# A change to a kernel

A Trainium2 kernel in raw Bass. Each change is traced through the code before it is run; then its result is given, and at the end why.

## The inputs

From the reference program:

~~~python
kernel_name = 'mk_xattn_ffn_d1_seqx_r4_ef2cb3'
~~~

The reference program's inputs, by name, type and shape:

~~~text
x: float32 [16, 256, 512]
fside_S2_0: float32 [256]
ctx_2048: float32 [16, 256, 512]
L0_xattn_k: float32 [32, 512]
L0_ffn_gate_w: float32 [64, 512]
L0_ffn_gate_up_proj: float32 [64, 512, 384]
L0_ffn_down_proj: float32 [64, 192, 512]
L0_ffn_shared_gate_w: float32 [384, 512]
L0_ffn_shared_up_w: float32 [384, 512]
L0_ffn_shared_down_w: float32 [512, 384]
~~~

## The kernel

This version passes the check below. Parts that the changes do not touch are left out, as marked.

~~~python
from contextlib import ExitStack
import numpy as np
import concourse.bass as bass
from concourse import mybir
F32 = mybir.dt.float32
F32R = mybir.dt.float32r
BF16 = mybir.dt.bfloat16
I32 = mybir.dt.int32
U32 = mybir.dt.uint32
ALU = mybir.AluOpType
ACT = mybir.ActivationFunctionType
AX = mybir.AxisListType
P = 128
B, D, L = 16, 256, 512
NH = 8
NT = D // NH
T = B * D
NC = L // P
E, K, CAP = 64, 6, 128
I = 192
SI = 2 * I
IH = I // 2
KVC = B * NH * NH
# ... lines 24 to 30 left out
NW = 4
NG = 8
NY = 4
def build(nc, x, skip, ctx_in, k, gate_w, gate_up, down, sh_gate, sh_up, sh_down,
# ... lines 35 to 37 left out
    filters = nc.dram_tensor("filters", [NT, 3, L + P], F32, kind="Internal").ap()
    with ExitStack() as stack:
        def sb(name, shape, dt=F32):
            return stack.enter_context(nc.sbuf_tensor(name, shape, dt))
        def ps(name, banks=1):
            return stack.enter_context(nc.psum_tensor(name, [P, banks * 512], F32))
        def sem(name):
            return stack.enter_context(nc.semaphore(name))
        sq = sb("sq", [P, 2, P])
        ident, same_b = sq[:, 0, :], sq[:, 1, :]
        ident16 = sb("ident16", [P, P], BF16)
        slot_c = sb("slot_c", [P, 1])
        eps = sb("eps", [P, 1])
        zeros = sb("zeros", [P, LP])
        gate_in = sb("gate_in", [E, L])
        gateT = sb("gateT", [P, NC, E])
        ring = sb("ring", [P, NW, NC * SI + 2 * L])
        stage = sb("stage", [P, NG, LP])
        xt, ct, v, x1 = (stage[:, 2 * n:2 * n + 2, 0:L] for n in range(4))
        gr = sb("gr", [P, 2, L])
# ... lines 58 to 72 stand in the diff
        kparts = [kv[0:NT, 0, part, NC - 1, 0:L + P] for part in range(2)]
        o = sb("o", [P, 2, NC, P])
        xr = sb("xr", [P, 2, L])
        xn = sb("xn", [P, 2, L])
        xT = sb("xT", [P, 2, NC, P])
        mean1, var1, sd1, rs1, nb1 = sb("mean1", [P, 1]), sb("var1", [P, 1]), sb("sd1", [P, 1]), sb("rs1", [P, 1]), sb("nb1", [P, 1])
        st2, mv2, sd2, rs2, nb2 = sb("st2", [P, 6]), sb("mv2", [P, 2]), sb("sd2", [P, 1]), sb("rs2", [P, 1]), sb("nb2", [P, 1])
        m8 = sb("m8", [P, 8])
        sc = sb("sc", [P, E + 2])
        s6 = sb("s6", [P, 8])
        marked = sb("marked", [P, E + 2])
        s8 = sb("s8", [P, 8])
        sc_all = sb("sc_all", [P, NT, E])
        mask = sb("mask", [P, NT, E], BF16)
        sums, rinv = sb("sums", [P, NT]), sb("rinv", [P, NT])
        tok = sb("tok", [P, E])
        idx_i = sb("idx_i", [P, E], I32)
        n_gu, n_d = NC * 2 * SI, SI // P * L
        sh_gu = split[:, 0:2 * n_gu].rearrange("p (a c n) -> p a c n", a=2, c=NC)
        sh_d = split[:, 2 * n_gu:2 * (n_gu + n_d)].rearrange("p (a c n) -> p a c n", a=2, c=SI // P)
        at = 2 * (n_gu + n_d)
        xTs = split[:, at:at + 4 * L].rearrange("p (s a c n) -> p s a c n", s=2, a=2, c=NC)
        hTs = split[:, at + 4 * L:at + 4 * L + 4 * SI].rearrange("p (s a c n) -> p s a c n", s=2, a=2, c=SI // P)
        c_d = split[0:IH, 0:8 * L].rearrange("p (s a c n) -> p s a c n", s=2, a=2, c=2)
        sg = vT[:].rearrange("p s c n -> p s (c n)")[:, :, 0:SI]
        hid = cT[:].rearrange("p s c n -> p s (c n)")[:, :, 0:SI]
        y = o[:].rearrange("p s c n -> p s (c n)")
        place = z[:].rearrange("p s n -> p (s n)")
        firsts, both, chosen = w[:, 1, 0:CAP], w[0:E, 1, 0:2 * CAP], w[0:E, 0, 0:CAP]
        xg = [stage[:, g, :] for g in range(NG)]
        eo = [y[:, 0, :], y[:, 1, :], w[:, 0, :], w[:, 1, :]]
        YY = [ps(f"Y{n}", 2) for n in range(2)]
        Y = [YY[n // 2][:, n % 2 * 512:(n % 2 + 1) * 512] for n in range(4)]
        TA, TB, OT, DX = ps("TA"), ps("TB"), ps("OT"), ps("DX")
        DN = [OT, DX]
        k_in, consts_in, small_in = sem("k_in"), sem("consts_in"), sem("small_in")
        gate_w_in, sh_gu_in, sh_down_in = sem("gate_w_in"), sem("sh_gu_in"), sem("sh_down_in")
        dve_setup, k_turned, k_high, k_low, filters_out, pads_out = sem("dve_setup"), sem("k_turned"), sem("k_high"), sem("k_low"), sem("filters_out"), sem("pads_out")
        dve_turn, pool_turn = sem("dve_turn"), sem("pool_turn")
        w_ps, w_sb = sem("w_ps"), sem("w_sb")
        tile_in, filter_in, g_ready = [sem("tile_in0"), sem("tile_in1")], sem("filter_in"), sem("g_ready")
# ... lines 114 to 125 stand in the diff
        max_ready, sc_ready, s8_ready = sem("max_ready"), sem("sc_ready"), sem("s8_ready")
        sc_kept, s6_ready = sem("sc_kept"), sem("s6_ready")
        sc_setup, marked_ready, mask_ready = sem("sc_setup"), sem("marked_ready"), sem("mask_ready")
        exp_ready, sums_ready, rinv_ready = sem("exp_ready"), sem("sums_ready"), sem("rinv_ready")
        prob_ready, prob_out, order_in = sem("prob_ready"), sem("prob_out"), sem("order_in")
        place_ps, place_sb, first_ready, first_cut = sem("place_ps"), sem("place_sb"), sem("first_ready"), sem("first_cut")
        half_in, chosen_ready, chosen_cut, chosen_ps = sem("half_in"), sem("chosen_ready"), sem("chosen_cut"), sem("chosen_ps")
        pad_ready, tok_ready = sem("pad_ready"), sem("tok_ready")
        b_xn_in, b_x1_in = [sem("b_xn_in0"), sem("b_xn_in1")], [sem("b_x1_in0"), sem("b_x1_in1")]
        b_xT_ps, b_xT_sb, gate_ps, up_ps = sem("b_xT_ps"), sem("b_xT_sb"), sem("gate_ps"), sem("up_ps")
        b_silu, b_hid, b_hT_ps, b_hT_sb, b_down = sem("b_silu"), sem("b_hid"), sem("b_hT_ps"), sem("b_hT_sb"), sem("b_down")
        y_ready, y_out = sem("y_ready"), [sem("y_out0"), sem("y_out1")]
        idx_ready = sem("idx_ready")
        weights_in = [sem(f"weights_in{r}") for r in range(NW)]
        gathered = [sem(f"gathered{r}") for r in range(NG)]
        c_xT_ps, c_xT_sb, c_gu, c_silu = sem("c_xT_ps"), sem("c_xT_sb"), sem("c_gu"), sem("c_silu")
        c_hid, c_hT_ps, c_hT_sb, c_down = sem("c_hid"), sem("c_hT_ps"), sem("c_hT_sb"), sem("c_down")
        c_hT_lo, c_d_high, c_d_low = sem("c_hT_lo"), sem("c_d_high"), sem("c_d_low")
        eo_ready, added = sem("eo_ready"), sem("added")
        def rows(dram, h):
            return dram.rearrange("(b h i) l -> h b i l", b=B, i=NH)[h]
        def landed(n, s, each):
            return (n - s) * (each // 2) + each
        def among(n, *numbers):
            return isinstance(n, int) and n in numbers
        x_f = x.rearrange("b d l -> (b d) l")
        c_f = ctx_in.rearrange("b d l -> (b d) l")
        skip_v = skip.rearrange("(h i) -> h i", i=NH)
        n_up = SI // P
        def weights(sp, e, r):
            sp.dma_start(ring[:, r, 0:NC * SI],
                         gate_up[e].rearrange("(p c) n -> p (c n)", p=P)).then_inc(weights_in[r], 16)
            sp.dma_start(ring[0:IH, r, NC * SI:],
                         down[e].rearrange("(p c) n -> p (c n)", p=IH)).then_inc(weights_in[r], 16)
        turn_bank = [TB, DX, TB, TB, Y[0], Y[1], TB, Y[2], Y[3], TB, Y[3]]
        n_turn = 2 * NC + n_up
        def shared_part(n):
            if n < 2 * NC:
                c, g = n // 2, n % 2
                return sh_gu[:, :, c, g * SI:(g + 1) * SI], turn_bank[n][:, 0:SI]
            return sh_d[:, :, n - 2 * NC, :], turn_bank[n][:, :]
        block = stack.enter_context(nc.Block())
        @block.sync
        def _(sp):
            def load_rows(h, s):
                sp.dma_start(xt[:, s, :], rows(x_f, h)).then_inc(tile_in[s], 16)
                sp.dma_start(ct[:, s, :], rows(c_f, h)).then_inc(tile_in[s], 16)
            def load_filter(h):
                parts, whole = filters[h, 0, 0:L], filters[h, 2, L - P:L]
                sp.dma_start(gr[:], bass.AP(parts.tensor, parts.offset, [[1, P], [L + P, 2], [1, L]])).then_inc(filter_in, 16)
# ... lines 176 to 182 stand in the diff
            sp.dma_start(gate_in[:], gate_w).then_inc(gate_w_in, 16)
            load_skip(0, 0)
            load_skip(1, 1)
            sp.wait_ge(k_high, 1)
            sp.wait_ge(k_low, 1)
            for part in range(2):
                sp.dma_start(filters[:, part, :], kparts[part].bitcast(F32)).then_inc(filters_out, 16)
            sp.dma_start(filters[:, 2, :], kpad).then_inc(filters_out, 16)
            load_rows(1, 1)
            sp.dma_start(slot_c[:], c_slot).then_inc(small_in, 16)
            sp.wait_ge(filters_out, 48)
            load_filter(0)
            sp.wait_ge(dve_setup, 3)
            sp.dma_start(xn_rows[T:T + CAP, :], zeros[:]).then_inc(pads_out, 16)
            sp.dma_start(out[T:T + CAP, :], zeros[:, 0:L]).then_inc(pads_out, 16)
            sp.dma_start(ring[:, 0, 0:n_up * L].rearrange("p (a l) -> p a l", a=n_up),
                         sh_gate.rearrange("(a p) l -> p a l", p=P)).then_inc(sh_gu_in, 16)
            sp.dma_start(ring[:, 1, 0:n_up * L].rearrange("p (a l) -> p a l", a=n_up),
                         sh_up.rearrange("(a p) l -> p a l", p=P)).then_inc(sh_gu_in, 16)
            sp.dma_start(ring[:, 2, 0:NC * SI].rearrange("p (a i) -> p a i", a=NC),
                         sh_down.rearrange("(a p) i -> p a i", p=P)).then_inc(sh_down_in, 16)
            def store(h, s):
                sp.wait_ge(x1_ready, h + 1)
# ... lines 206 to 213 stand in the diff
                if not among(h, NT - 1):
                    sp.wait_ge(g_ready, h + 1)
                    load_filter(h + 1)
                if not among(h, NT - 3, NT - 2, NT - 1):
# ... lines 218 to 224 stand in the diff
            with sp.Fori(0, 13) as i:
                iteration(i * 2 + 3, 1)
                iteration(i * 2 + 4, 0)
            for h in range(NT - 3, NT):
                iteration(h, h % 2)
            def b_load_xn(t, s):
                if among(t, 0, 1):
                    sp.wait_ge(xT_ps, NT - 1 + t)
                    sp.wait_ge(xn_out[s], NT // 2 * 16)
                else:
                    sp.wait_ge(b_xT_ps, t - 1)
                sp.dma_start(xn[:, s, :], rows(xn_rows[0:T, 0:L], t)).then_inc(b_xn_in[s], 16)
            def b_load_x1(t, s):
                sp.wait_ge(x1_out[s], landed(t, s, 16))
                sp.dma_start(xr[:, s, :], rows(x1_rows, t)).then_inc(b_x1_in[s], 16)
            def b_store(t, s):
                sp.wait_ge(y_ready, t + 1)
                sp.dma_start(rows(out[0:T, :], t), y[:, s, :]).then_inc(y_out[s], 16)
# ... lines 243 to 257 left out
            sp.wait_ge(o_done, NC * NT)
# ... lines 259 to 262 left out
            for b in range(B):
                sp.dma_start(xn_rows[b * D:(b + 1) * D, L:].rearrange("(h j) e -> j h e", j=NH),
                             sc_all[b * NH:(b + 1) * NH, :, :]).then_inc(prob_out, 16)
# ... lines 266 to 283 left out
                    sp.wait_ge(c_down, i * NW + r + 1)
                    weights(sp, i * NW + r + NW, r)
        @block.tensor
        def _(pe):
            pe.wait_ge(consts_in, 16)
            pe.wait_ge(gate_w_in, 16)
            for c in range(NC):
                last = pe.transpose(Y[0][:, c * E:(c + 1) * E], gate_in[:, c::NC], ident[0:E, 0:E])
            last.then_inc(w_ps, 1)
            def transposes(h, s):
                pe.wait_ge(v_ready, h + 1)
                for c in range(NC):
                    last = pe.transpose(TA[:, c * P:(c + 1) * P], v[:, s, c * P:(c + 1) * P], ident)
                last.then_inc(vT_ps, 1)
# ... lines 298 to 306 stand in the diff
                    if c == 0:
                        pe.wait_ge(g_ready, h + 1)
                    if c < NC - 1:
                        pe.wait_ge(kv_ready, h * (NC - 1) + c + 1)
                    else:
                        pe.wait_ge(kvp_ready, h * NC + NC)
                    if not (among(h, 0) and c < 2):
                        pe.wait_ge(z_done, u - 1)
                n = slice(half * 512, (half + 1) * 512)
                y = YY[c % 2][:, n]
                for a in range(min(c, NC - 2) + 1):
                    high, low = (toep[:, s, part, (c - a) * P:(c - a + 1) * P] for part in range(2))
                    pe.matmul(y, high, kv[:, s, 0, a, n], start=(a == 0), stop=False)
                    pe.matmul(y, high, kv[:, s, 1, a, n], start=False, stop=False)
                    last = pe.matmul(y, low, kv[:, s, 0, a, n], start=False, stop=(a == c))
                if c == NC - 1:
                    last = pe.matmul(y, toep0[:, s, :], kv3[s][:, n], start=False, stop=True)
# ... lines 324 to 330 stand in the diff
            def turn_xn(h, s):
                pe.wait_ge(xn_ready, h + 1)
                for c in range(NC):
                    last = pe.transpose(TA[:, c * P:(c + 1) * P], xn[:, s, c * P:(c + 1) * P], ident)
                last.then_inc(xT_ps, 1)
            def router(h, s):
                pe.wait_ge(xT_sb, h + 1)
                for c in range(NC):
                    last = pe.matmul(DX[:, 0:E], xT[:, s, c, :], gateT[:, c, :], start=(c == 0), stop=(c == NC - 1))
                last.then_inc(logit_ps, 1)
            def turn_weights(n):
                if n == 0:
# ... lines 343 to 349 stand in the diff
                    pe.wait_ge(z_done, NC * NT)
                else:
                    before = max(m for m in range(n) if turn_bank[m] is turn_bank[n])
                    pe.wait_ge(sh_lo, before + 1)
                if n < 2 * NC:
                    c, g = n // 2, n % 2
                    pe.wait_ge(sh_gu_in, 32)
                    for a in range(n_up):
                        last = pe.transpose(turn_bank[n][:, a * P:(a + 1) * P],
                                            ring[:, g, a * L + c:(a + 1) * L:NC], ident)
                else:
                    a = n - 2 * NC
                    pe.wait_ge(sh_down_in, 16)
                    for c in range(NC):
                        last = pe.transpose(turn_bank[n][:, c * P:(c + 1) * P],
                                            ring[:, 2, c * SI + a * P:c * SI + (a + 1) * P], ident)
                last.then_inc(w_ps, 1)
            def iteration(h, s):
                conv(h, s, 0, 0)
                conv(h, s, 0, 1)
                if not among(h, NT - 1):
                    pe.wait_ge(vT_sb, h + 1)
# ... lines 372 to 378 stand in the diff
                conv(h, s, 1, 0)
                conv(h, s, 1, 1)
                if not among(h, 0):
                    turn_o(h - 1, 1 - s)
                if among(h, NT - 1):
                    turn_weights(1)
                conv(h, s, 2, 0)
                conv(h, s, 2, 1)
                if among(h, NT - 1):
                    turn_weights(2)
                conv(h, s, 3, 0)
                if not among(h, 0):
                    if not among(h, NT - 1):
                        pe.wait_ge(vT_sb, h + 2)
                    turn_xn(h - 1, 1 - s)
                if among(h, NT - 1):
# ... lines 395 to 403 stand in the diff
            pe.wait_ge(w_sb, 1)
            for h in range(3):
                iteration(h, h % 2)
            with pe.Fori(0, 13) as i:
                iteration(i * 2 + 3, 1)
                iteration(i * 2 + 4, 0)
            for h in range(NT - 3, NT):
                iteration(h, h % 2)
            def places(g):
                if g == 0:
                    pe.wait_ge(mask_ready, NT)
                    pe.wait_ge(dve_setup, 4)
                    pe.wait_ge(x1_ready, NT)
                    pe.wait_ge(sc_ready, NT)
# ... lines 418 to 424 left out
            def turn_chosen():
                pe.wait_ge(chosen_ready, NF)
                pe.wait_ge(b_hT_lo, LIST_AT - 1)
                pe.transpose(TB[:, SI:SI + E], chosen, ident[0:E, 0:E]).then_inc(chosen_ps, 1)
            def b_turn(t, s):
                pe.wait_ge(b_xn_in[s], landed(t, s, 16))
# ... lines 431 to 433 left out
            def b_half(t, s, g):
                for c in range(NC):
                    for a, b in ((0, 0), (0, 1), (1, 0)):
                        last = pe.matmul(Y[2 * s + g][:, 0:SI], xTs[:, s, a, c, :], sh_gu[:, b, c, g * SI:(g + 1) * SI],
# ... lines 438 to 482 left out
            pe.wait_ge(sc_ready, NT - 1)
# ... lines 484 to 513 left out
            def c_up(e, s, r, part):
                for c in range(2 * part, 2 * part + 2):
                    last = pe.matmul(Y[s][:, 0:SI], xT[:, s, c, :], ring[:, r, c * SI:(c + 1) * SI],
# ... lines 517 to 557 left out
                c_iteration(e, e % NG, last=(e == E - 1))
            c_turn_hid(E - 1, 1)
            pe.wait_ge(eo_ready, E - 2)
            c_out(E - 1, 1)
        @block.scalar
        def _(act):
            act.wait_ge(k_in, 16)
            act.activation(kpad[:, 0:L], z[0:NT, 0, ::-1], ACT.Copy).then_inc(k_turned, 1)
            act.wait_ge(k_turned, 1)
            act.wait_ge(dve_setup, 1)
            act.activation(kparts[0], kpad, ACT.Copy).then_inc(k_high, 1)
            def minus_mean1(h, s):
                act.wait_ge(tile_in[s], landed(h, s, 32))
                if not among(h, 0):
# ... lines 572 to 578 stand in the diff
                act.activation(v[:, s, :], xt[:, s, :], ACT.Square, bias=mean1[:, 0:1], accum_out=var1[:]).then_inc(ln1_var, 1)
            def sqrt1(h):
                act.wait_ge(ln1_var, h + 1)
                if not among(h, 0):
                    act.wait_ge(ln1_rstd, h)
                act.activation(sd1[:], var1[:], ACT.Sqrt, bias=eps[:, 0:1], scale=1.0 / L).then_inc(ln1_sd, 1)
            def apply1(h, s):
                act.wait_ge(ln1_nb, h + 1)
                act.activation(v[:, s, :], xt[:, s, :], ACT.Identity, bias=nb1[:, 0:1], scale=rs1[:, 0:1]).then_inc(v_ready, 1)
            def filter_blocks(h, s):
                act.wait_ge(filter_in, h * 32 + 32)
                if not among(h, 0, 1):
# ... lines 591 to 601 stand in the diff
                    act.wait_ge(kvp_ready, (h - 1) * NC)
                act.activation(vT[:, s, :, :].rearrange("p c n -> p (c n)"), TA[:, :], ACT.Copy).then_inc(vT_sb, 1)
                act.wait_ge(cT_ps, h + 1)
                if not among(h, 0, 1):
                    act.wait_ge(z_done, (h - 1) * NC)
                act.activation(cT[:, s, :, :].rearrange("p c n -> p (c n)"), TB[:, :], ACT.Copy).then_inc(cT_sb, 1)
            def kv_high_part(h, s, c):
                act.wait_ge(kvp_ready, h * NC + c + 1)
                if not among(h, 0, 1) and c == 0:
                    act.wait_ge(conv_done, (h - 1) * NC)
                act.activation(kv[:, s, 0, c, :], kvp[c], ACT.Copy).then_inc(kv_high, 1)
            def sqrt2(h):
                act.wait_ge(ln2_mv, h + 1)
                act.activation(sd2[:], mv2[:, 1:2], ACT.Sqrt, bias=eps[:, 0:1]).then_inc(ln2_sd, 1)
            def apply2(h, s):
                act.wait_ge(ln2_nb, h + 1)
                if not among(h, 0, 1):
                    act.wait_ge(xn_out[s], landed(h - 2, s, 16))
                act.activation(xn[:, s, :].rearrange("p (c q) -> p c q", c=NC), x1[:, s, :].rearrange("p (q c) -> p c q", c=NC),
                               ACT.Identity, bias=nb2[:, 0:1], scale=rs2[:, 0:1]).then_inc(xn_ready, 1)
            def evacuate_xn(h, s):
# ... lines 623 to 625 left out
                act.activation(xT[:, s, :, :].rearrange("p c n -> p (c n)"), TA[:, :], ACT.Copy).then_inc(xT_sb, 1)
            def keep_scores(h):
                act.wait_ge(sc_ready, h + 1)
                act.activation(sc_all[:, bass.ds(h, 1), :].rearrange("p a e -> p (a e)"), sc[:, 0:E], ACT.Copy).then_inc(sc_kept, 1)
            def experts_mask(h):
                act.wait_ge(marked_ready, h + 1)
                mk = mask[:, bass.ds(h, 1), :].rearrange("p a e -> p (a e)")
                act.activation(mk, marked[:, 0:E], ACT.Relu, scale=1.0 / MARK).then_inc(mask_ready, 1)
            def shared_high(n):
                part, bank = shared_part(n)
                act.wait_ge(w_ps, n + 2)
                if n == 0:
                    act.wait_ge(conv_done, NC * (NT - 1))
                if n == 2 * NC:
                    act.wait_ge(conv_done, NC * NT)
                act.activation(part[:, 0, :], bank, ACT.Copy).then_inc(w_sb, 1)
# ... lines 642 to 648 stand in the diff
                if nxt:
                    evacuate(h + 1, 1 - s)
                else:
                    shared_high(0)
                    shared_high(1)
                if nxt2:
                    minus_mean1(h + 2, s)
                if nxt:
                    kv_high_part(h + 1, 1 - s, 0)
                if nxt2:
                    squares1(h + 2, s)
                if nxt:
                    kv_high_part(h + 1, 1 - s, 1)
                if nxt2:
# ... lines 663 to 670 left out
                if nxt:
# ... lines 672 to 682 left out
            act.activation(gateT[:].rearrange("p c e -> p (c e)"), Y[0][:, 0:NC * E], ACT.Copy).then_inc(w_sb, 1)
# ... lines 684 to 690 left out
            def b_evacuate(t, s):
# ... lines 692 to 694 left out
                act.activation(xTs[:, s, 0, :, :].rearrange("p c n -> p (c n)"), TA[:, :], ACT.Copy).then_inc(b_xT_sb, 1)
            def b_gate(t, s):
# ... lines 697 to 699 left out
                act.activation(sg[:, s, :], Y[2 * s][:, 0:SI], ACT.Silu).then_inc(b_silu, 1)
            def b_evacuate_hid(t, s):
# ... lines 702 to 704 left out
                act.activation(hTs[:, s, 0, :, :].rearrange("p c n -> p (c n)"), TB[:, 0:SI], ACT.Copy).then_inc(b_hT_sb, 1)
# ... lines 706 to 742 left out
            def c_evacuate(e, s, first=False):
# ... lines 744 to 748 left out
                act.activation(xT[:, s, :, :].rearrange("p c n -> p (c n)"), TA[:, :], ACT.Copy).then_inc(c_xT_sb, 1)
# ... lines 750 to 756 left out
            def c_evacuate_hid(e, s):
# ... lines 758 to 762 left out
                act.activation(hTs[0:IH, s, 0, 0:2, :].rearrange("p c n -> p (c n)"), TB[0:IH, 0:2 * P], ACT.Copy).then_inc(c_hT_sb, 1)
            def c_down_high(e, r):
# ... lines 765 to 768 left out
                act.activation(c_d[:, s, 0, :, :].rearrange("p c n -> p (c n)"), ring[0:IH, r, NC * SI:], ACT.Copy).then_inc(c_d_high, 1)
# ... lines 770 to 777 left out
            c_evacuate(0, 0, first=True)
            for e in range(NW):
                c_iteration(e, e)
            with act.Fori(1, E // NW - 1) as i:
                for r in range(NW):
                    c_iteration(i * NW + r, r)
            for e in range(E - NW, E):
                c_iteration(e, e % NW, last=(e == E - 1))
            c_evacuate_hid(E - 1, 1)
        @block.gpsimd
        def _(pool):
            def product(h, s, c):
                if c == 0:
                    pool.wait_ge(vT_sb, h + 1)
# ... lines 792 to 799 stand in the diff
                to = kvp[c] if c < NC - 1 else kv3[s]
                pool.tensor_tensor(to.rearrange("p (b j i) -> p b j i", i=NH, j=NH), a, d,
                                   ALU.mult).then_inc(kvp_ready, 1)
            def low_part(h, s, c):
                pool.wait_ge(kvp_ready, h * NC + c + 1)
                pool.wait_ge(kv_high, h * (NC - 1) + c + 1)
                if not among(h, 0, 1) and c == 0:
# ... lines 807 to 817 stand in the diff
                low_part(h, s, 0)
# ... lines 819 to 828 stand in the diff
                tile(i * 2 + 3, 1)
                tile(i * 2 + 4, 0)
            tile(NT - 1, 1)
            pool.wait_ge(pads_out, 32)
            def fetch(e):
                r = e % NG
                if e >= NG:
                    pool.wait_ge(eo_ready, e - NG + 1)
                pool.sem_inc(pool_turn, 1)
                pool.indirect_dma_start(out=xg[r], out_offset=None, in_=xn_rows,
                                        in_offset=bass.IndirectOffsetOnAxis(ap=idx_i[:, e:e + 1], axis=0),
                                        ).then_inc(gathered[r], 16)
            def add(e):
                pool.wait_ge(eo_ready, e + 1)
# ... lines 843 to 845 left out
                pool.indirect_dma_start(out=out, out_offset=bass.IndirectOffsetOnAxis(ap=idx_i[:, e:e + 1], axis=0),
                                        in_=eo[e % NY], in_offset=None, compute_op=ALU.add).then_inc(added, 16)
            for s in range(2):
                pool.wait_ge(xn_out[s], NT // 2 * 16)
            pool.wait_ge(prob_out, B * 16)
# ... lines 851 to 855 left out
            for e in range(E):
                if e + NG - 1 < E:
                    fetch(e + NG - 1)
                add(e)
            pool.wait_ge(added, E * 16)
        @block.vector
        def _(dve):
# ... lines 863 to 869 left out
            dve.memset(s6[:, K:], OTHER).then_inc(sc_setup, 1)
            dve.wait_ge(consts_in, 16)
            dve.tensor_copy(ident16[:], ident).then_inc(dve_setup, 1)
            def rstd1(h):
                dve.wait_ge(ln1_sd, h + 1)
                if not among(h, 0):
                    dve.wait_ge(v_ready, h)
                dve.reciprocal(rs1[:], sd1[:]).then_inc(ln1_rstd, 1)
            def shift1(h):
                dve.wait_ge(ln1_rstd, h + 1)
                dve.tensor_scalar(nb1[:], mean1[:, 0:1], rs1[:, 0:1], None, ALU.mult).then_inc(ln1_nb, 1)
            def stats2(h, s):
                dve.wait_ge(x1_ready, h + 1)
# ... lines 883 to 888 left out
                dve.bn_aggr(mv2[:], st2[:]).then_inc(ln2_mv, 1)
            def rstd2(h):
                dve.wait_ge(ln2_sd, h + 1)
                dve.reciprocal(rs2[:], sd2[:]).then_inc(ln2_rstd, 1)
            def shift2(h):
                dve.wait_ge(ln2_rstd, h + 1)
                dve.tensor_scalar(nb2[:], mv2[:, 0:1], rs2[:, 0:1], -1.0, ALU.mult, ALU.mult).then_inc(ln2_nb, 1)
            def times(h, s, c):
                dve.wait_ge(conv_done, h * NC + c + 1)
                if not (among(h, 0) and c < 2):
                    dve.wait_ge(o_done, h * NC + c - 1)
                m = cT[:, s, c, :].rearrange("p (b i) -> p b i", i=NH).unsqueeze(2).to_broadcast([P, B, NH, NH])
                dve.tensor_tensor(zz[c % 2].rearrange("p (b j i) -> p b j i", j=NH, i=NH),
                                  YY[c % 2][:, :].rearrange("p (b j i) -> p b j i", j=NH, i=NH), m, ALU.mult).then_inc(z_done, 1)
# ... lines 903 to 919 stand in the diff
            def best_logit(h):
                dve.wait_ge(logit_ps, h + 1)
                dve.sem_inc(dve_turn, 1)
                dve.max(m8[:], DX[:, 0:E]).then_inc(max_ready, 1)
            def scores(h):
                dve.wait_ge(max_ready, h + 1)
                if not among(h, 0):
                    dve.wait_ge(sc_kept, h)
                dve.tensor_scalar(sc[:, 0:E], DX[:, 0:E], m8[:, 0:1], FLOOR, ALU.subtract, ALU.max).then_inc(sc_ready, 1)
            def best_scores(h):
                dve.wait_ge(sc_ready, h + 1)
                dve.sem_inc(dve_turn, 1)
# ... lines 932 to 938 stand in the diff
                    dve.wait_ge(mask_ready, h)
                dve.sem_inc(dve_turn, 1)
                dve.match_replace(marked[:], s6[:], sc[:], MARK).then_inc(marked_ready, 1)
            def shared_low(n):
                part, bank = shared_part(n)
                dve.wait_ge(w_sb, n + 2)
                dve.tensor_tensor(part[:, 1, :], bank, part[:, 0, :].bitcast(F32), ALU.subtract).then_inc(sh_lo, 1)
            def iteration(h, s):
                prev, prev2 = not among(h, 0), not among(h, 0, 1)
                nxt, nxt2 = not among(h, NT - 1), not among(h, NT - 2, NT - 1)
                if prev:
                    times(h - 1, 1 - s, 3)
                if prev2:
                    best_logit(h - 2)
# ... lines 953 to 973 stand in the diff
                    stats2(h - 1, 1 - s)
                if not nxt:
                    shared_low(1)
                if prev:
                    mean2(h - 1)
                total(h, s, 1)
                if prev:
                    rstd2(h - 1)
                if nxt2:
                    rstd1(h + 2)
                if prev:
# ... lines 985 to 991 stand in the diff
                if not nxt:
                    shared_low(3)
# ... lines 994 to 1002 stand in the diff
                iteration(h, h % 2)
            with dve.Fori(0, 13) as i:
                iteration(i * 2 + 3, 1)
                iteration(i * 2 + 4, 0)
            for h in range(NT - 3, NT):
                iteration(h, h % 2)
            def order_places(g):
                dve.wait_ge(place_ps, g + 1)
                if g == 0:
                    dve.wait_ge(order_in, 16)
                dve.tensor_tensor(place[:, g * 512:(g + 1) * 512], place[:, g * 512:(g + 1) * 512], DN[g % 2][:, :],
                                  ALU.mult).then_inc(place_sb, 1)
            def first_best(n):
                if n == 0:
# ... lines 1017 to 1037 left out
            def tokens():
                dve.wait_ge(chosen_ps, 1)
                dve.tensor_scalar(tok[:], TB[:, SI:SI + E], 0.0, slot_c[:, 0:1], ALU.is_equal, ALU.mult).then_inc(pad_ready, 1)
                dve.wait_ge(pad_ready, 1)
                dve.tensor_tensor(tok[:], tok[:], TB[:, SI:SI + E], ALU.subtract).then_inc(tok_ready, 1)
                dve.wait_ge(tok_ready, 1)
                dve.tensor_scalar(idx_i[:], tok[:], float(T), None, ALU.add).then_inc(idx_ready, 1)
# ... lines 1045 to 1048 left out
            def b_hidden_low(t, s):
                dve.wait_ge(b_hT_sb, t + 1)
                dve.tensor_tensor(hTs[:, s, 1, :, :].rearrange("p c n -> p (c n)"), TB[:, 0:SI],
                                  hTs[:, s, 0, :, :].rearrange("p c n -> p (c n)").bitcast(F32), ALU.subtract).then_inc(b_hT_lo, 1)
            def b_hidden(t, s):
                dve.wait_ge(b_silu, t + 1)
                dve.wait_ge(up_ps, t + 1)
                if not among(t, 0, 1):
                    dve.wait_ge(b_hT_ps, t - 1)
                dve.tensor_tensor(hid[:, s, :], Y[2 * s + 1][:, 0:SI], sg[:, s, :], ALU.mult).then_inc(b_hid, 1)
            def b_result(t, s):
                dve.wait_ge(b_down, t + 1)
                dve.wait_ge(b_x1_in[s], landed(t, s, 16))
                if not among(t, 0, 1):
                    dve.wait_ge(y_out[s], landed(t - 2, s, 16))
                dve.tensor_tensor(y[:, s, :], DN[s][:, :], xr[:, s, :], ALU.add).then_inc(y_ready, 1)
# ... lines 1065 to 1070 stand in the diff
            b_rows_low(0, 0)
            shared_low(7)
            add_x1(NT - 1, 1)
            best_scores(NT - 2)
            stats2(NT - 1, 1)
            mean2(NT - 1)
            rstd2(NT - 1)
            six_scores(NT - 2)
            shift2(NT - 1)
            experts_marked(NT - 2)
            shared_low(8)
            best_logit(NT - 1)
            scores(NT - 1)
            best_scores(NT - 1)
            six_scores(NT - 1)
# ... lines 1086 to 1089 left out
            dve.tensor_reduce(sums[:], sc_all[:], AX.X, ALU.add).then_inc(sums_ready, 1)
# ... lines 1091 to 1096 left out
            dve.tensor_tensor(sc_all[:], sc_all[:], rinv[:].unsqueeze(2).to_broadcast([P, NT, E]),
                              ALU.mult).then_inc(prob_ready, 1)
# ... lines 1099 to 1130 left out
            def c_hidden(e, s):
# ... lines 1132 to 1136 left out
                dve.tensor_tensor(hid[:, s, 0:I], Y[s][:, I:2 * I], sg[:, s, 0:I], ALU.mult).then_inc(c_hid, 1)
            def c_result(e, g):
# ... lines 1139 to 1144 left out
                dve.tensor_scalar(eo[r], DN[s][:, :], xg[g][:, bass.ds(e + L, 1)], None, ALU.mult).then_inc(eo_ready, 1)
# ... lines 1146 to 1149 left out
            def c_down_low(e, r):
                s = r % 2
                dve.wait_ge(c_d_high, e + 1)
                dve.tensor_tensor(c_d[:, s, 1, :, :].rearrange("p c n -> p (c n)"), ring[0:IH, r, NC * SI:],
# ... lines 1154 to 1170 left out
def constants():
    p = np.arange(P)
    b, j = p // NH, p % NH
    sq = np.stack([np.eye(P), b[:, None] == b[None]], 1).astype(np.float32)
    tile = np.arange(NT).reshape(1, NT // 2, 2).transpose(2, 0, 1)[:, :, :, None]
    order = T - ((b * D + j)[None, None, None, :] + NH * tile)
    order = np.broadcast_to(order.reshape(2, 1, T // 2), (2, E, T // 2)).astype(np.float32)
    return {"sq": sq, "order": order.reshape(P, T // 2), "slot": np.arange(P, dtype=np.float32).reshape(P, 1)}
def kernel(**inputs):
# ... lines 1180 to 1193 left out
    return r.results[0]["out_0_dram"][:T].reshape(B, D, L)
~~~

## The check

Each version is built for the chip and then run in the instruction-level simulator with its race detector on. The run must end, and the outputs must be finite and agree with the reference within bounds. A version can fail by a data race, a semaphore race, a deadlock, NaN or inf, wrong values, a read of memory that it has not written, or a refusal by the build. The simulator fills memory that was never written with NaN and refuses most reads of bytes that still belong to an earlier tile.

## Change 1, to the kernel above

~~~diff
--- before.py
+++ after.py
@@ -58,15 +58,16 @@
         gr0 = sb("gr0", [P, P])
         toep = sb("toep", [P, 2, 2, L], F32R)
         toep0 = sb("toep0", [P, 2, P])
-        skip_c = sb("skip_c", [P, 2, 1])
+        skip_c = sb("skip_c", [P, 2, NH])
         w = sb("w", [P, 2, L])
-        skip_b = sb("skip_b", [P, 2, P])
+        vct = sb("vct", [P, NC * B])
         vT = sb("vT", [P, 2, NC, P])
         cT = sb("cT", [P, 2, NC, P])
         split = sb("split", [P, 2 * 2 * NC * KVC], F32R)
         kv = split[:].rearrange("p (s a c n) -> p s a c n", s=2, a=2, c=NC)
-        kvp = [ring[:, 3, 0:KVC], ring[:, 3, KVC:2 * KVC], ring[:, 0, SI * NC:]]
-        kv3 = [ring[:, 1, SI * NC:], ring[:, 2, SI * NC:]]
+        kvp_all = ring[:, 0:NC - 1, SI * NC:]
+        kvp = [kvp_all[:, n, :] for n in range(NC - 1)]
+        kv3 = [ring[:, 3, 0:KVC], ring[:, 3, KVC:2 * KVC]]
         z = sb("z", [P, 4, 512])
         zz = [z[:, 2 * n:2 * n + 2, :].rearrange("p s n -> p (s n)") for n in range(2)]
         kin, kpad = z[0:NT, 0, :], zz[1][0:NT, 0:L + P]
@@ -114,12 +115,12 @@
         skip_in = [sem("skip_in0"), sem("skip_in1")]
         ln1_mean, ln1_var, ln1_sd, ln1_rstd = sem("ln1_mean"), sem("ln1_var"), sem("ln1_sd"), sem("ln1_rstd")
         ln1_nb, ln2_nb, kvp_ready, kv_high = sem("ln1_nb"), sem("ln2_nb"), sem("kvp_ready"), sem("kv_high")
-        skip_ready = sem("skip_ready")
+        diag_ready, vct_ready, skip_ready, o_whole = sem("diag_ready"), sem("vct_ready"), sem("skip_ready"), sem("o_whole")
         b_xT_lo, b_hT_lo, sh_lo = sem("b_xT_lo"), sem("b_hT_lo"), sem("sh_lo")
-        v_ready, w_ready = sem("v_ready"), sem("w_ready")
-        vT_ps, cT_ps, dx_ps, vT_sb, cT_sb = sem("vT_ps"), sem("cT_ps"), sem("dx_ps"), sem("vT_sb"), sem("cT_sb")
+        v_ready = sem("v_ready")
+        vT_ps, cT_ps, vT_sb, cT_sb = sem("vT_ps"), sem("cT_ps"), sem("vT_sb"), sem("cT_sb")
         kv_ready, conv_done, z_done, o_done = sem("kv_ready"), sem("conv_done"), sem("z_done"), sem("o_done")
-        dc_ready, xr_ready, oT_ps, x1_ready = sem("dc_ready"), sem("xr_ready"), sem("oT_ps"), sem("x1_ready")
+        xr_in, oT_ps, x1_ready = [sem("xr_in0"), sem("xr_in1")], sem("oT_ps"), sem("x1_ready")
         ln2_stats, ln2_mv, ln2_sd, ln2_rstd = sem("ln2_stats"), sem("ln2_mv"), sem("ln2_sd"), sem("ln2_rstd")
         xn_ready, xT_ps, xT_sb, logit_ps = sem("xn_ready"), sem("xT_ps"), sem("xT_sb"), sem("logit_ps")
         x1_out, xn_out = [sem("x1_out0"), sem("x1_out1")], [sem("xn_out0"), sem("xn_out1")]
@@ -176,7 +177,7 @@
                 sp.dma_start(gr0[:], bass.AP(whole.tensor, whole.offset, [[1, P], [1, P]])).then_inc(filter_in, 16)
             def load_skip(h, s):
                 row = skip_v[h]
-                sp.dma_start(skip_c[:, s, :], bass.AP(row.tensor, row.offset, [[0, B], [1, NH], [1, 1]])).then_inc(skip_in[s], 16)
+                sp.dma_start(skip_c[:, s, :], bass.AP(row.tensor, row.offset, [[0, P], [1, NH]])).then_inc(skip_in[s], 16)
             sp.dma_start(kin, k).then_inc(k_in, 16)
             load_rows(0, 0)
             sp.dma_start(sq[:], c_sq).then_inc(consts_in, 16)
@@ -206,8 +207,12 @@
                 sp.dma_start(rows(x1_rows, h), x1[:, s, :]).then_inc(x1_out[s], 16)
                 sp.wait_ge(xn_ready, h + 1)
                 sp.dma_start(rows(xn_rows[0:T, 0:L], h), xn[:, s, :]).then_inc(xn_out[s], 16)
+            def load_residual(h, s):
+                if not among(h, 0, 1):
+                    sp.wait_ge(x1_ready, h - 1)
+                sp.dma_start(xr[:, s, :], rows(x_f, h)).then_inc(xr_in[s], 16)
             def load_tile(h, s):
-                sp.wait_ge(xr_ready, h - 1)
+                sp.wait_ge(cT_ps, h - 1)
                 load_rows(h, s)
                 load_skip(h, s)
             def iteration(h, s):
@@ -218,7 +223,10 @@
                     load_tile(h + 3, 1 - s)
                 if not among(h, 0):
                     store(h - 1, 1 - s)
+                if not among(h, NT - 1):
+                    load_residual(h + 1, 1 - s)
             load_tile(2, 0)
+            load_residual(0, 0)
             iteration(0, 0)
             iteration(1, 1)
             iteration(2, 0)
@@ -298,9 +306,6 @@
                 for c in range(NC):
                     last = pe.transpose(TB[:, c * P:(c + 1) * P], ct[:, s, c * P:(c + 1) * P], ident)
                 last.then_inc(cT_ps, 1)
-                pe.wait_ge(w_ready, h + 1)
-                pe.wait_ge(skip_ready, h + 1)
-                pe.matmul(DX[:, :], skip_b[:, s, :], w[:, s, :], start=True, stop=True).then_inc(dx_ps, 1)
             def conv(h, s, c, half):
                 u = h * NC + c
                 if half == 0:
@@ -324,7 +329,7 @@
                 if half == 1:
                     last.then_inc(conv_done, 1)
             def turn_o(h, s):
-                pe.wait_ge(o_done, h * NC + NC)
+                pe.wait_ge(o_whole, h + 1)
                 for c in range(NC):
                     last = pe.transpose(OT[:, c * P:(c + 1) * P], o[:, s, c, :], ident)
                 last.then_inc(oT_ps, 1)
@@ -343,7 +348,6 @@
                     pe.wait_ge(cT_sb, NT)
                 elif n == 1:
                     pe.wait_ge(sc_ready, NT - 2)
-                    pe.wait_ge(xr_ready, NT)
                 elif n in (4, 5):
                     pe.wait_ge(z_done, NC * NT - 1)
                 elif n in (7, 8):
@@ -372,7 +376,6 @@
                     pe.wait_ge(cT_sb, h + 1)
                     if not among(h, 0, 1):
                         pe.wait_ge(xT_sb, h - 1)
-                        pe.wait_ge(sc_ready, h - 1)
                     transposes(h + 1, 1 - s)
                 else:
                     turn_weights(0)
@@ -395,9 +398,9 @@
                     turn_weights(3)
                 conv(h, s, 3, 1)
                 if not among(h, 0):
-                    if not among(h, NT - 1):
-                        pe.wait_ge(xr_ready, h + 2)
-                    else:
+                    if not among(h, 1):
+                        pe.wait_ge(sc_ready, h - 1)
+                    if among(h, NT - 1):
                         pe.wait_ge(sh_lo, 2)
                     router(h - 1, 1 - s)
             transposes(0, 0)
@@ -572,7 +575,6 @@
                     act.wait_ge(ln1_nb, h)
                 if not among(h, 0, 1):
                     act.wait_ge(vT_ps, h - 1)
-                    act.wait_ge(w_ready, h - 1)
                 act.activation(v[:, s, :], xt[:, s, :], ACT.Copy, scale=-1.0 / L, accum_out=mean1[:]).then_inc(ln1_mean, 1)
             def squares1(h, s):
                 act.wait_ge(ln1_mean, h + 1)
@@ -591,11 +593,6 @@
                     act.wait_ge(conv_done, (h - 1) * NC)
                 act.activation(toep0[:, s, :], gr0[:, ::-1], ACT.Copy)
                 act.activation(toep[:, s, :, :], gr[:, :, ::-1], ACT.Copy).then_inc(g_ready, 1)
-            def skip_block(h, s):
-                act.wait_ge(skip_in[s], landed(h, s, 16))
-                if not among(h, 0, 1):
-                    act.wait_ge(dx_ps, h - 1)
-                act.activation(skip_b[:, s, :], same_b, ACT.Copy, scale=skip_c[:, s, :]).then_inc(skip_ready, 1)
             def evacuate(h, s):
                 act.wait_ge(vT_ps, h + 1)
                 if not among(h, 0, 1):
@@ -642,7 +639,6 @@
             def iteration(h, s):
                 prev, nxt, nxt2 = not among(h, -1, 0), not among(h, NT - 1), not among(h, NT - 2, NT - 1)
                 if nxt:
-                    skip_block(h + 1, 1 - s)
                     filter_blocks(h + 1, 1 - s)
                 if not among(h, -1, 0, 1):
                     keep_scores(h - 2)
@@ -792,8 +788,10 @@
                     pool.wait_ge(cT_sb, h + 1)
                 if c < NC - 1:
                     if not among(h, 0):
+                        pool.wait_ge(diag_ready, h * 2 - 1)
                         pool.wait_ge(kv_ready, (h - 1) * (NC - 1) + c + 1)
                 elif not among(h, 0, 1):
+                    pool.wait_ge(diag_ready, h * 2 - 2)
                     pool.wait_ge(conv_done, (h - 1) * NC)
                 a = vT[:, s, c, :].rearrange("p (b i) -> p b i", i=NH).unsqueeze(2).to_broadcast([P, B, NH, NH])
                 d = cT[:, s, c, :].rearrange("p (b j) -> p b j", j=NH).unsqueeze(3).to_broadcast([P, B, NH, NH])
@@ -807,11 +805,6 @@
                     pool.wait_ge(conv_done, (h - 1) * NC)
                 pool.tensor_tensor(kv[:, s, 1, c, :], kvp[c], kv[:, s, 0, c, :].bitcast(F32),
                                    ALU.subtract).then_inc(kv_ready, 1)
-            def v_ctx(h, s):
-                pool.wait_ge(v_ready, h + 1)
-                if not among(h, 0, 1):
-                    pool.wait_ge(dx_ps, h - 1)
-                pool.tensor_tensor(w[:, s, :], v[:, s, :], ct[:, s, :], ALU.mult).then_inc(w_ready, 1)
             def tile(h, s):
                 product(h, s, 0)
                 product(h, s, 1)
@@ -819,10 +812,7 @@
                 product(h, s, 2)
                 low_part(h, s, 1)
                 product(h, s, 3)
-                if not among(h, NT - 1):
-                    v_ctx(h + 1, 1 - s)
                 low_part(h, s, 2)
-            v_ctx(0, 0)
             for h in range(3):
                 tile(h, h % 2)
             with pool.Fori(0, 14) as i:
@@ -903,17 +893,36 @@
             def total(h, s, c):
                 dve.wait_ge(z_done, h * NC + c + 1)
                 dve.tensor_reduce(o[:, s, c, :], zz[c % 2].rearrange("p (n i) -> p n i", i=NH), AX.X, ALU.add).then_inc(o_done, 1)
+            def diagonals(h, s, last):
+                dve.wait_ge(kvp_ready, h * NC + (NC if last else NC - 1))
+                if not last:
+                    dve.wait_ge(skip_in[s], landed(h, s, 16))
+                    if not among(h, 0, 1):
+                        dve.wait_ge(o_whole, h - 1)
+                n, c = (1, NC - 1) if last else (NC - 1, 0)
+                products = kv3[s].unsqueeze(1) if last else kvp_all
+                products = products.rearrange("p c (b n) -> p c b n", b=B)[:, :, :, 0:NH * NH:NH + 1]
+                skips = skip_c[:, s, :].unsqueeze(1).unsqueeze(1).to_broadcast([P, n, B, NH])
+                dve.tensor_tensor(w[:, s, c * P:(c + n) * P].rearrange("p (c b i) -> p c b i", c=n, i=NH),
+                                  products, skips, ALU.mult).then_inc(diag_ready, 1)
+            def v_ctx(h, s):
+                dve.wait_ge(diag_ready, h * 2 + 2)
+                if not among(h, 0):
+                    dve.wait_ge(skip_ready, h)
+                dve.tensor_reduce(vct[:], w[:, s, :].rearrange("p (n i) -> p n i", i=NH), AX.X, ALU.add).then_inc(vct_ready, 1)
             def skip_term(h, s):
-                dve.wait_ge(dx_ps, h + 1)
-                dve.tensor_tensor(DX[:, :], DX[:, :], ct[:, s, :], ALU.mult).then_inc(dc_ready, 1)
-            def residual(h, s):
-                dve.wait_ge(dc_ready, h + 1)
-                if not among(h, 0, 1):
-                    dve.wait_ge(x1_ready, h - 1)
-                dve.tensor_tensor(xr[:, s, :], DX[:, :], xt[:, s, :], ALU.add).then_inc(xr_ready, 1)
+                dve.wait_ge(vct_ready, h + 1)
+                dve.tensor_tensor(w[:, s, :].rearrange("p (n i) -> p n i", i=NH),
+                                  cT[:, s, :, :].rearrange("p c (b i) -> p (c b) i", i=NH),
+                                  vct[:].unsqueeze(2).to_broadcast([P, NC * B, NH]), ALU.mult).then_inc(skip_ready, 1)
+            def add_skip(h, s):
+                dve.wait_ge(o_done, h * NC + NC)
+                dve.wait_ge(skip_ready, h + 1)
+                whole = o[:, s, :, :].rearrange("p c n -> p (c n)")
+                dve.tensor_tensor(whole, whole, w[:, s, :], ALU.add).then_inc(o_whole, 1)
             def add_x1(h, s):
                 dve.wait_ge(oT_ps, h + 1)
-                dve.wait_ge(xr_ready, h + 1)
+                dve.wait_ge(xr_in[s], landed(h, s, 16))
                 if not among(h, 0, 1):
                     dve.wait_ge(x1_out[s], landed(h - 2, s, 16))
                 dve.tensor_tensor(x1[:, s, :], OT[:, :], xr[:, s, :], ALU.add).then_inc(x1_ready, 1)
@@ -932,7 +941,7 @@
                 dve.max(s8[:], sc[:, 0:E]).then_inc(s8_ready, 1)
             def six_scores(h):
                 dve.wait_ge(s8_ready, h + 1)
-                dve.tensor_copy(s6[:, 0:K], s8[:, 0:K]).then_inc(s6_ready, 1)
+                dve.tensor_scalar(s6[:, 0:K], s8[:, 0:K], 1.0, None, ALU.mult).then_inc(s6_ready, 1)
             def experts_marked(h):
                 dve.wait_ge(s6_ready, h + 1)
                 if not among(h, 0):
@@ -953,21 +962,20 @@
                     scores(h - 2)
                 if prev:
                     total(h - 1, 1 - s, 3)
+                    add_skip(h - 1, 1 - s)
                 times(h, s, 0)
                 if prev2:
                     best_scores(h - 2)
-                if nxt:
-                    skip_term(h + 1, 1 - s)
-                else:
+                diagonals(h, s, False)
+                if not nxt:
                     shared_low(0)
                 total(h, s, 0)
                 times(h, s, 1)
+                diagonals(h, s, True)
                 if prev2:
                     six_scores(h - 2)
                 if prev:
                     add_x1(h - 1, 1 - s)
-                if nxt:
-                    residual(h + 1, 1 - s)
                 if prev2:
                     experts_marked(h - 2)
                 if prev:
@@ -985,7 +993,9 @@
                     shift2(h - 1)
                 if nxt2:
                     shift1(h + 2)
+                v_ctx(h, s)
                 times(h, s, 2)
+                skip_term(h, s)
                 if not nxt:
                     shared_low(2)
                 total(h, s, 2)
@@ -994,9 +1004,6 @@
             for h in range(2):
                 rstd1(h)
                 shift1(h)
-                if h == 0:
-                    skip_term(0, 0)
-                    residual(0, 0)
             dve.wait_ge(small_in, 16)
             dve.wait_ge(sc_setup, 2)
             for h in range(3):
@@ -1065,6 +1072,7 @@
             times(NT - 1, 1, 3)
             best_logit(NT - 2)
             total(NT - 1, 1, 3)
+            add_skip(NT - 1, 1)
             scores(NT - 2)
             for n in range(4, 7):
                 shared_low(n)
~~~

### Trace

1. The diff, hunk by hunk.
 - Buffers: `skip_c` goes from [P,2,1] to [P,2,NH]; `skip_b` leaves and `vct` [P,64] arrives; `kvp` moves to the tails of ring slots 0 to 2, `kv3` to ring slot 3.
 - Semaphores: `diag_ready`, `vct_ready`, `o_whole`, `xr_in[2]` arrive; `w_ready`, `dx_ps`, `dc_ready`, `xr_ready` leave; `skip_ready` changes owner.
 - SP: `load_skip` broadcasts 8 values to all partitions; `load_residual` fills `xr`; `load_tile` waits on `cT_ps` instead of `xr_ready`.
 - PE: the DX matmul leaves `transposes`; `turn_o` waits on `o_whole`; the `sc_ready` wait moves from `transposes` to `router`; `turn_weights(1)` loses `xr_ready`.
 - ACT: `skip_block` and one `w_ready` wait leave.
 - Pool: `v_ctx` leaves; `product` gains `diag_ready` waits.
 - DVE: `diagonals`, `v_ctx`, `skip_term`, `add_skip` arrive, `residual` leaves, `add_x1` waits on `xr_in`, `six_scores` becomes a multiply by 1.0.

2. Layout. A ring slot holds 4·384 + 2·512 = 2560 floats. `kvp_all` is columns 1536:2560 of slots 0 to 2, which is 1024 = KVC each. The shared weights are loaded to columns 0:1536 of those slots (3·512 and 4·384), so they miss it. `kv3` takes 0:1024 and 1024:2048 of slot 3. The expert loads into the ring stand partly in left-out lines; their first waits cannot be judged.

3. Shapes of `diagonals`. (b n) with b=16 gives n=64, and `0:NH * NH:NH + 1` takes 0, 9, ..., 63: eight elements, the j=i products of v and c. The skips broadcast to [P,3,16,8] or [P,1,16,8]; `w` columns c·128 onward match. `vct` is 512/8 = 64 = NC·B. All operands are fp32 SBUF from partition 0. These are legal.

4. Does Pool overwrite products before `diagonals` reads them? Each tile adds two to `diag_ready`. For h=1, `h * 2 - 1` = 1: tile 0's first diagonal is done before `kvp` is rewritten. For h=2, the value is 3. For `kv3[s]`, `h * 2 - 2` = 2 at h=2: both diagonals of tile 0 are done. At h=31 the values are 61 and 60, again the right tiles. The other readers of `kvp`, ACT and `low_part`, are covered by `kv_ready`.

5. Reuse of `w` and `o`. `diagonals(h,s,False)` waits `o_whole >= h - 1`, which is `add_skip(h-2)`, the last reader of that slot. `v_ctx` waits `diag_ready >= 2h+2`, `skip_term` waits `vct_ready`, and `add_skip` waits `skip_ready` and all four `o_done`. `vct` is rewritten only after `skip_ready >= h`. The chain on DVE is explicit.

6. Residual. `load_residual(h,s)` waits `x1_ready >= h - 1`, so `add_x1(h-2)` has read `xr[s]`. `landed(h,s,16)` is 16 for tiles 0 and 1, 32 for 2 and 3. Only one load per parity is open at a time, since `add_x1` itself waited for the previous one.

7. DX after the move. `router(h-1)` at h=2 waits `sc_ready >= 1`, after `scores(0)`; `scores` reads DX after `best_logit`. This is the last reader of the old logits, so the bank is free.

8. What did the removed `xr_ready` wait protect? `load_tile(h,s)` rewrites `xt[s]`, `ct[s]` and, through `load_skip`, `skip_c[s]`. Now it waits only `sp.wait_ge(cT_ps, h - 1)`. For `load_tile(2,0)` that is `cT_ps >= 1`: the transposes of tile 0 are finished. For `xt`, the ACT readers precede `v_ready`, which PE waits for; for `ct`, PE's transposes are the last reader, as Pool's `v_ctx` is gone and `skip_term` now uses other buffers. Those two are ordered.

9. Who reads `skip_c` now? Before, `skip_block` on ACT read it, PE consumed `skip_b` after `skip_ready`, and `xr_ready` came after that on DVE. Now `diagonals(h,s,False)` and `diagonals(h,s,True)` on DVE read `skip_c[:, s, :]`. Their earliest condition is `kvp_ready >= h * NC + 3`. Run by hand for tile 0: `transposes(0,0)` raises `cT_ps` to 1. SP then issues `load_rows(2,0)` and `load_skip(2,0)`, whose destination is `skip_c[:, 0, :]`. Meanwhile ACT must evacuate TA and TB, Pool must make three products, and only then does DVE read `skip_c[:, 0, :]` for tile 0.

10. Does another SP wait close this? Before `load_tile(2,0)` SP waits `k_high`, `k_low`, `filters_out` and `dve_setup >= 3`; none follows `diagonals(0)`. Nor does `cT_ps`: PE's transposes wait for `v_ready`, never `diag_ready`. The wait inside `diagonals`, `skip_in[0] >= 16`, orders the first load before the read but does not hold the second load after it.

11. Middle trip. SP iteration h issues `load_tile(h + 3, 1 - s)` after `g_ready >= h+1` and `cT_ps >= h+2`. The latter comes from `transposes(h+1)` in PE iteration h. The slot overwritten belongs to tile h+1, read by `diagonals(h+1, ...)` in DVE iteration h+1. Earlier `x1_ready` waits in SP's order reach only `add_x1(h-2)`, in DVE iteration h-1. At h=10, skip values of tile 13 replace those of tile 11 with nothing ordering them after tile 11's read. The fault is in every such trip, up to the last load, tile 31 at h=28.

12. Is the pair of loads itself ordered? Only `diagonals` waits on `skip_in`, so no wait on `skip_in` itself stands between load 0 and load 2 into `skip_c[0]`. The Trainium skill's DMA page says two DMAs through the same engine are not ordered in their writes, and that two in flight on one semaphore can together fill its count. Here SP waits `filters_out >= 48`, for stores queued behind load 0, before it issues load 2, so the two loads are likely ordered.

13. Deadlock check. `diagonals` waits for products 0 to 3 of its own tile; product 3 needs older convolutions, older diagonals, ACT's evacuation and, through the low parts ahead of it on Pool, ACT's `kv_high`. No wait here depends on a later DVE instruction in the printed lines.

14. Weighing. The new chain on `w`, `vct`, `o` and `kvp` holds. The fault is `skip_c`: its reader moved later, to DVE's own tile iteration, while the reload's guard moved earlier, to `cT_ps`. Write against read on `skip_c[:, 0, :]` is unordered from tile 2's load, on every schedule. Wrong skip factors in the output rank behind. The forecast is a data race.

Verdict before the run: it fails with a data race (chance of passing: 4 in 100).

### Result

The version failed with a data race.

~~~text
RaceCondition: Single-core race (core 0)
READ(skip_c) without proper synchronization with prior op WRITE(skip_c) that updates skip_in0 to 32, but this READ only waited on skip_in0 >= 16. The prior op is SDMA packets on HWDGE queue of SP (qSPDynamicHW) engines 0,1,2,3,4,5,6,7,8,9,10,11,12,13,14,15 (#22 on engine 0).
Prior Instruction I-79 :  SP DMACopy out=[dt.float32@skip_c_set:[[16, 128], [1, 8]]] in=[dt.float32@in_fside_S2_0_dram_set+16:[[0, 128], [1, 8]]] queue=qSPDynamicHW mode=Copy oob_is_err=True cce_op=AluOpType.bypass single_packet=False ant_dge_precooked=True  update:S[skip_in0]+=16
Current Instruction I-4030 : DVE TensorTensor wait:S[skip_in0]>=16 out=[dt.float32@w_set:[[1024, 128], [1, 384]]] in=[dt.float32@ring_set+1536:[[10240, 128], [2560, 3], [64, 16], [9, 8]], dt.float32@skip_c_set:[[16, 128], [0, 3], [0, 16], [1, 8]]] op=AluOpType.mult  update:S[diag_ready]++1
~~~

## Trying a fix

Steps 8 to 11 found this fault. I-79 is a load into `skip_c[:, 0, :]` that lifts `skip_in0` to 32, while I-4030, the first `diagonals`, waits for 16. A repair must hold each reload behind both diagonals of two tiles earlier. Beside `load_residual` that wait adds no early stall.

~~~diff
--- before.py
+++ after.py
@@ -212,8 +212,10 @@
                     sp.wait_ge(x1_ready, h - 1)
                 sp.dma_start(xr[:, s, :], rows(x_f, h)).then_inc(xr_in[s], 16)
+                if not among(h, 0, 1):
+                    sp.wait_ge(diag_ready, h * 2 - 2)
+                    load_skip(h, s)
             def load_tile(h, s):
                 sp.wait_ge(cT_ps, h - 1)
                 load_rows(h, s)
-                load_skip(h, s)
             def iteration(h, s):
                 if not among(h, NT - 1):
~~~

Tile 2 now loads after `diag_ready >= 2`, tile 31 after 60, so bytes and `skip_in` counts are ordered. A deadlock is unlikely: SP's earlier waits for tile h+1 end at `xn_ready >= h`, which `best_logit(h - 1)` already needs before `diagonals(h + 1, ...)`. Each tile is still loaded once. The remaining risk is a hidden second fault, likely where left-out expert loads reuse the moved `kv3` or `kvp` bytes. A pass is the likelier outcome. Chance of passing: 82 in 100.

The patched version passed the check.

The pass confirms, in the simulator, that a reload held behind the diagonals of two tiles earlier cures the fault; the patched version was not run on a chip. The move does this already: `x1_ready >= h - 1` in `load_residual` follows `add_skip(h - 2)`, which comes after both diagonals of tile h-2, so the `diag_ready` wait states that order outright. From tile 2 on, the skip load gives up its place up to three tiles ahead and goes out one tile ahead. The forecast says that the waits "end at `xn_ready >= h`", but the `x1_ready >= h` of `load_residual` still stands between it and the new wait. It repeats the wait in `store`, so the deadlock argument is unchanged. Its risk about expert loads rested on left-out lines.

## Why change 1 failed

The deciding rule is the code's own: in this kernel a slot that another engine reads may be reloaded only after a wait that follows its last reader. Before the change `xr_ready` stood in `load_tile`. It followed `dc_ready`, `dx_ps` and `skip_ready`, hence `skip_block`'s read.

A chip could give wrong values: nothing in the failing code holds the DMA until the read, so tile 0 could take tile 2's factors (not run).

The trace in hindsight. The forecast of a data race was right. Steps 8 to 11 decided it, and they hold: the `cT_ps` guard, the later reader on DVE, and no SP wait in between. Step 1 lists `skip_term` as arriving on DVE, where that name already stood and its body and its calls changed.

In the patched version the reload follows a diagonal that already waited for the first load on `skip_in`.

Step 2 left the expert loads' first waits open, as they rest on left-out lines. The patched version's pass bears out, for the simulator, what steps 4, 5, 7 and 13 say of `kvp`, `w`, DX and deadlock.

To carry over. When a change moves the last reader of a double-buffered slot to another engine or a later point, trace the wait before every reload of that slot to the new reader, including small operands that share a load routine with larger ones.
